# A change to a kernel

A Trainium2 kernel in raw Bass. Each change is traced through the code before it is run; then its result is given, and at the end why.

## The inputs

From the reference program:

~~~python
kernel_name = 'mk_flamingo_gated_d1_seqx_r4_0a0707'
~~~

The reference program's inputs, by name, type and shape:

~~~text
x: float32 [4, 1024, 256]
ctx_768: float32 [4, 154, 192]
mask_BxS2_bk0: bool [4, 154]
g_xattn: float32 [1]
g_ffn: float32 [1]
L0_xattn_W_q: float32 [256, 512]
L0_xattn_W_k: float32 [192, 512]
L0_xattn_W_v: float32 [192, 512]
L0_xattn_W_o: float32 [512, 256]
L0_xattn_b_o: float32 [256]
L0_ffn_gate_w: float32 [32, 256]
L0_ffn_e_bias: float32 [32]
L0_ffn_up_w: float32 [32, 128, 256]
L0_ffn_down_w: float32 [32, 256, 128]
L0_ffn_shared_up_w: float32 [512, 256]
L0_ffn_shared_down_w: float32 [256, 512]
~~~

## The kernel

This version passes the check below. Parts that the changes do not touch are left out, as marked.

~~~python
from contextlib import ExitStack
import concourse.bass as bass
from concourse import mybir
F32 = mybir.dt.float32
BF16 = mybir.dt.bfloat16
I32 = mybir.dt.int32
U32 = mybir.dt.uint32
U8 = mybir.dt.uint8
ALU = mybir.AluOpType
ACT = mybir.ActivationFunctionType
AX_X = mybir.AxisListType.X
P = 128
EPS = 1e-5
BIG = 3.0e38
RSQRT_MAGIC = 1597463007.0
ROUTED_SCALE = 2.5
N_TOK, D = 4096, 256
NB, J = 4, 154
NH, DH, INNER = 8, 64, 512
KC, MC = D // P, INNER // P
NE, NG, GE, TOPG, TOPK = 32, 8, 4, 4, 6
NT = N_TOK // P
TB = 4
NBLK = NT // TB
JP = 160
NCH = NH * JP // P
N_WIN = 8
BANK_H = (3, 2, 3)
BANK_0 = (0, 3, 5)
HALVES = ((0, 4), (1, 5), (2, 6), (3, 7))
REGION = N_TOK + P
N_TILES = 224
N_PAIRS = N_TILES // 2
DUMMY = NE * REGION
WIN = P + J + P
V_SIZE = N_WIN * P
V_AT = NT * D
K_AT = V_AT + NB * V_SIZE
PROB_AT = K_AT + MC * NB * J
Q_AT = PROB_AT + NCH * P
ATT_AT = Q_AT + MC * P
TAIL = NE * 512
RING_BANKS = (0, 1, 2, 3, 4, 5, 7)
FIRST_Q = 11
HEAD_ORDER = ((0, 0), (1, 1), (0, 1), (1, 2), (2, 2), (3, 3), (2, 3), (3, 4), (4, 5), (5, 6), (4, 6), (5, 7), (6, 7),
              (7, 8), (6, 8), (7, 9))
C_EYE, C_IOTA, C_BASE, C_TRI, C_CUM, C_TILE, C_EXP, C_SEG, C_PAD, C_DST = 0, 128, 160, 192, 320, 448, 672, 673, 674, 675
C_ALL = C_DST + TB * TOPK
PAUSE = 320
R_ID, R_W, R_TO, R_BASE, ROW = D, D + TOPK, D + 2 * TOPK, D + 3 * TOPK, D + 3 * TOPK + 2
GAP = 5
DVE_NORM = tuple(t for t in range(10, NT) if t % 4 in (2, 3))
ROW_0 = DUMMY - TOPK * N_TOK
SEG_END = (4, 8, 12, 16, 20, 24, 28, 30, 31, NT)
NSEG = len(SEG_END)
NTAB = -(-NSEG // 4)
TABLES = [(4 * a, min(4, NSEG - 4 * a) * NE) for a in range(NTAB)]
DONE = [-(-((TOPK * P * t + NE * (P - 1)) // P) // 2) for t in SEG_END[:-1]]
PART_LOAD = {DONE[g] + 4 + 3 * i: 4 * g + i for g in range(6) for i in range(4)}
PART_LOAD.update({DONE[6] + 4 + 2 * i: 24 + i for i in range(4)})
STORED = sum(p + 13 < N_PAIRS for p in PART_LOAD)
N_EARLY, N_LAST = len(PART_LOAD), NT - SEG_END[6]
SHARED_STEP = {2 + 5 * i: i for i in range(8 * (NBLK - GAP) - TB)}
def flamingo_block(nc, x, ctx_t, mask, g_xattn, g_ffn, w_q, w_k, w_v, w_o, b_o, gate_t, e_bias,
# ... lines 65 to 67 left out
    rows = nc.dram_tensor("routed_rows", [DUMMY + NE * P + P, ROW], F32, kind="Internal").ap()
    parts = nc.dram_tensor("token_parts", [TOPK * N_TOK + N_TILES * P, D], F32, kind="Internal").ap()
    part_tiles = parts[0:TOPK * N_TOK, :].rearrange("(t p k) d -> t p (k d)", p=P, k=TOPK)
    with ExitStack() as ctx:
        def sb(name, shape, dt):
            return ctx.enter_context(nc.sbuf_tensor(name, shape, dt))
        def sem(name):
            return ctx.enter_context(nc.semaphore(name))
        ps = ctx.enter_context(nc.psum_tensor("ps", [P, 8, 512], F32))
# ... lines 77 to 183 left out
        end_i = sb("end_i", [1, NE], I32)
        flat = hid[:, :, :, :].rearrange("p a s n -> p (a s n)")
        wk, wv, wq, wo = [flat[:, i * 1024:(i + 1) * 1024].rearrange("p (c n) -> p c n", c=n)
                          for i, n in enumerate((2, 2, KC, MC))]
        ctx_w = mid[:, 0:2 * NB * WIN].rearrange("p (c b w) -> p c b w", c=2, b=NB)
        s_x = [sem(f"x_loaded_{i}") for i in range(4)]
        s_wk = sem("key_weights_loaded")
        s_wv = sem("value_weights_loaded")
        s_ctx = [sem(f"context_loaded_{i}") for i in range(2)]
        s_wq = sem("query_output_weights_loaded")
        s_const = sem("constants_loaded")
        s_mrow = sem("mask_row_loaded")
        s_sh = sem("shared_weights_loaded")
        s_we = [sem(f"expert_weights_loaded_{i}") for i in range(3)]
        s_clr = sem("buffers_cleared")
        s_ready = sem("constants_ready")
        s_tanh = sem("tanh_ready")
        s_mask = sem("mask_row_ready")
        s_wos = sem("output_weights_scaled")
        s_xb = sem("output_bias_added")
        s_mp = sem("map_psum")
        s_ma = sem("map_saved_by_act")
        s_mv = sem("map_saved_by_dve")
        s_xn1 = sem("normed_1")
        s_x1p = sem("normed_1_t_psum")
        s_x1t = sem("normed_1_t")
        s_qp = sem("queries_psum")
        s_q = sem("queries")
        s_sc = sem("scores_psum")
        s_half = sem("bank_1_writes_of_row_half")
        s_max = sem("max_ready")
        s_exp = sem("exp_ready")
        s_rs = sem("sum_inverted")
        s_pn = sem("prob_ready")
        s_pnv = sem("prob_ready_by_dve")
        s_ptp = sem("prob_t_psum")
        s_pt = sem("prob_t")
        s_hp = sem("heads_out_t_psum")
        s_at = sem("heads_out_t")
        s_av = sem("attn_out_psum")
        s_x1 = sem("residual_ready")
        s_xn2 = sem("normed_2")
        s_x2p = sem("normed_2_t_psum")
        s_x2t = sem("normed_2_t")
        s_up = sem("shared_hidden_psum")
        s_relu = sem("shared_relu")
        s_h = sem("shared_hidden")
        s_dn = sem("shared_out_psum")
        s_acc = sem("shared_added")
        s_dn2 = sem("late_shared_out_psum")
        s_acc2 = sem("late_shared_added")
        s_lg = sem("logits_psum")
        s_le = sem("logits_exp")
        s_lt = sem("logits_exp_t_psum")
        s_sel = sem("selection_ready")
        s_rk = sem("rank_psum")
        s_rkr = sem("rank_taken")
        s_slot = sem("slots_ready")
        s_sca = [sem(f"rows_scattered_{i}") for i in range(3)]
        s_cnt = sem("counts_psum")
        s_til = sem("tiles_ready")
        s_cum = sem("tiles_cumulated_psum")
        s_pst = sem("tile_compare_ready")
        s_tab = sem("tile_table_psum")
        s_end = sem("expert_ends_ready")
        s_row = sem("tile_table_ready")
        s_zf = sem("padding_cleared")
# ... lines 251 to 267 left out
        def normed_blk(b):
            return norm_sets[b % 3 if b < NBLK - 1 else 3]
        def normed(t):
            return normed_blk(t // TB)[:, t % TB, :]
        block = ctx.enter_context(nc.Block())
        def map_groups():
            for b in range(0, NB, 2):
                for m in range(MC):
                    yield "k", b // 2, m
                for i in range(2):
                    for n in range(2):
                        yield "v", b + i, n
        groups = list(map_groups())
        def saved(eng, g):
            return (g + 2) // 2 if eng == 0 else (g + 1) // 2
        @block.sync
        def _(sp):
# ... lines 285 to 299 left out
            sp.dma_start(w_exp[:, 16:NE, :], w_moe[:, 16:NE, :]).then_inc(s_we[2], 16)
            sp.wait_ge(s_end, 1)
            regs = [[sp.alloc_register(f"sp_row_{i}_{j}") for j in range(4)] for i in range(4)]
            for q in range(NE // 4):
# ... lines 304 to 312 left out
            def load_rows(p):
                if p % 2 == 0:
                    sp.load(regs[p // 2 % 4], row_i[0:1, 2 * p:2 * p + 4])
                if p >= 6:
                    sp.wait_ge(s_xtp, p - 5)
                    sp.wait_ge(s_pick, (p - 6) // 2 + 1)
                for j in range(2):
                    at = sp.snap(regs[p // 2 % 4][p % 2 * 2 + j], min_val=0, max_val=DUMMY + NE * P)
                    sp.dma_start(ring[:, p % 6, j, :], rows[bass.ds(at, P), :]).then_inc(s_ld[p % 6], 16)
            def store(t):
                sp.wait_ge(s_fin, t + 1)
                sp.dma_start(out_tiles[t], x_all[:, t, :]).then_inc(s_st, 16)
# ... lines 325 to 329 left out
            for i in range(N_LAST):
                t = NT - N_LAST + i
                if t in SEG_END:
                    done = DONE[SEG_END.index(t) + 1] if t < SEG_END[-2] else N_PAIRS
                    for j in range(8):
                        sp.wait_ge(s_ys[j], 32 * -(-(done - j) // 8))
# ... lines 336 to 340 left out
        def _(pool):
# ... lines 342 to 354 left out
            def add_bias(t):
                if t % 8 == 0:
                    pool.wait_ge(s_x[t // 8], 16)
                nc.gpsimd.tensor_tensor(x_all[:, t, :], x_in[:, t, :], bias_o[:], ALU.add).then_inc(s_xb, 1)
# ... lines 359 to 361 left out
            def normalise(T):
                pool.wait_ge(s_rs, T + 1)
                p3 = prob[T % 3].rearrange("p (h j) -> p h j", h=NH)[:, :, 0:J]
                nc.gpsimd.tensor_tensor(p3, p3, rsum[:, T % 2, :].unsqueeze(2).broadcast_to([P, NH, J]),
                                        ALU.mult).then_inc(s_pn, 1)
            paused = [0]
            def pause():
                if paused[0]:
                    pool.wait_ge(s_pause, paused[0])
                else:
                    pool.wait_ge(s_xb, NT)
                paused[0] += 1
                nc.gpsimd.memset(bias_o[:].bitcast(BF16)[:, 0:PAUSE], 0.0).then_inc(s_pause, 1)
            def scatter(i):
                t, k = i // TOPK, i % TOPK
                if t % TB == 0 and k == 0:
                    pool.wait_ge(s_slot, t // TB + 1)
                nc.gpsimd.indirect_dma_start(
                    rows, bass.IndirectOffsetOnAxis(ap=slots[:, t, k:k + 1], axis=0), normed(t), None
                ).then_inc(s_sca[t // TB % 3], 16)
                pause()
# ... lines 383 to 398 left out
                for j in range(2):
                    nc.gpsimd.indirect_dma_start(
                        parts, bass.IndirectOffsetOnAxis(ap=place[:, p // 2 % 8, p % 2 * 2 + j:p % 2 * 2 + j + 1], axis=0),
                        y_sb[p % 8][:, j * D:(j + 1) * D], None,
                        bounds_check=bound, oob_is_err=False).then_inc(s_ys[p % 8], 16)
                    pause()
        @block.scalar
        def _(act):
            A = nc.scalar
            for b in range(0, NB, 2):
                for c in range(2):
                    act.dma_start(ctx_w[:, c, b:b + 2, P:P + J],
                                  ctx_t[:, c, b * J:(b + 2) * J].rearrange("p (b j) -> p b j", b=2)).then_inc(s_ctx[b // 2], 16)
            act.dma_start(gates[:, 0:1], g_xattn.partition_broadcast(P)).then_inc(s_const, 16)
            act.dma_start(gates[:, 1:2], g_ffn.partition_broadcast(P)).then_inc(s_const, 16)
            act.dma_start(cst[:], consts).then_inc(s_const, 16)
            act.dma_start(bias_o[:], b_o.partition_broadcast(P)).then_inc(s_const, 16)
            act.dma_start(bias_e[:], e_bias.partition_broadcast(P)).then_inc(s_const, 16)
            act.dma_start(gate_w[:], gate_t).then_inc(s_const, 16)
            act.dma_start(mask_u8, mask.rearrange("b j -> (b j)").partition_broadcast(P)).then_inc(s_mrow, 16)
            act.wait_ge(s_const, 16 * 6)
            A.activation(tanh_g[:], gates[:], ACT.Tanh).then_inc(s_tanh, 1)
            act.drain()
            def save_x1t(T):
                act.wait_ge(s_x1p, T + 1)
                A.activation(x1t[:, :, :].rearrange("p c n -> p (c n)"), ps[:, 6, 0:256], ACT.Copy).then_inc(s_x1t, 1)
            def save_q(T):
                act.wait_ge(s_qp, T + 1)
                A.activation(q_t[:, :, :].rearrange("p m n -> p (m n)"), ps[:, 6, :], ACT.Copy).then_inc(s_q, 1)
            for g, (kind, b, n) in enumerate(groups):
                if g % 2:
                    continue
                bank = RING_BANKS[g % 7]
                act.wait_ge(s_mp, g + 1)
                if g == FIRST_Q + 1:
                    save_x1t(0)
                if g == FIRST_Q + 3:
                    save_q(0)
                if g == 8:
                    act.wait_ge(s_wq, 32)
                    A.activation(wo, wo, ACT.Copy, scale=tanh_g[:, 0:1]).then_inc(s_wos, 1)
                if kind == "k":
                    A.activation(k_all[:, n, 2 * b * J:2 * (b + 1) * J], ps[:, bank, 0:2 * J], ACT.Copy,
                                 scale=DH ** -0.5).then_inc(s_ma, 1)
                else:
                    A.activation(v_all[b][:, 512 * n:512 * n + 512], ps[:, bank, :], ACT.Copy).then_inc(s_ma, 1)
            def exps(T, q):
                act.wait_ge(s_max, 3 * T + q + 1)
                if q == 0 and T >= 3:
                    act.wait_ge(s_ptp, 3 * T - 6)
                for i in range(BANK_H[q]):
                    h = BANK_0[q] + i
                    ins = A.activation(prob[T % 3][:, h * JP:h * JP + J], ps[:, q, i * J:(i + 1) * J], ACT.Exp,
                                       bias=nmax[:, T % 2, h:h + 1], accum_out=esum[:, T % 2, h:h + 1])
                ins.then_inc(s_exp, 1)
            def save_prob_t(T, g):
                act.wait_ge(s_ptp, 3 * T + g + 1)
                if g == 0 and T >= 1:
                    act.wait_ge(s_hp, T)
                n = 256 if g == 2 else 512
                A.activation(prob_t[:, 512 * g:512 * g + n], ps[:, 3 + g % 2, 0:n], ACT.Copy).then_inc(s_pt, 1)
            def save_heads(T):
                act.wait_ge(s_hp, T + 1)
                A.activation(att_t, ps[:, 7, :], ACT.Copy).then_inc(s_at, 1)
            def hidden(i, s):
                act.wait_ge(s_up, 4 * i + s + 1)
                if s == 0 and i >= 2:
                    act.wait_ge(s_dn, 2 * (i - 1))
                h = h_shared[i][:, s, :]
                A.activation(h, ps[:, s, :], ACT.Relu).then_inc(s_relu, 1)
                act.drain()
                A.activation(h, h, ACT.Square).then_inc(s_h, 1)
            def hidden_late(i, s):
                act.wait_ge(s_up, 4 * i + s + 1)
                if s == 0 and i == GAP:
                    act.wait_ge(s_dn, 2 * GAP)
                if s == 0 and i > GAP:
                    act.wait_ge(s_dn2, 4 * (i - GAP))
                h = h_late[:, s, :]
                A.activation(h, ps[:, 4, :], ACT.Relu).then_inc(s_relu, 1)
                act.drain()
                A.activation(h, h, ACT.Square).then_inc(s_h, 1)
            def save_x2t(b, j):
                act.wait_ge(s_x2p, 2 * b + j + 1)
                if b == NBLK - 1:
                    act.wait_ge(s_av, NT)
                A.activation(x2t[b][:, :, 256 * j:256 * j + 256].rearrange("p c (t n) -> p c t n", t=2),
                             ps[:, 5 - j, :].rearrange("p (t c n) -> p c t n", t=2, c=KC), ACT.Copy).then_inc(s_x2t, 1)
            def logits_exp(b):
                act.wait_ge(s_lg, b + 1)
                if b >= 1:
                    act.wait_ge(s_lt, b)
                A.activation(exp_t[:], ps[:, 5, 0:P], ACT.Exp, scale=-1.0).then_inc(s_le, 1)
            for T in range(NT + 3):
                if T >= 3:
                    save_heads(T - 3)
                if T + 1 < NT:
                    save_x1t(T + 1)
                if 2 <= T < NT + 2:
                    save_prob_t(T - 2, 0)
                if T < NT:
                    exps(T, 0)
                if T % 4 == 3 and T >= 7:
                    save_x2t((T - 7) // 4, 0)
                    save_x2t((T - 7) // 4, 1)
                if T < NT:
                    exps(T, 1)
                    exps(T, 2)
                if T + 1 < NT:
                    save_q(T + 1)
                if 2 <= T < NT + 2:
                    save_prob_t(T - 2, 1)
                    save_prob_t(T - 2, 2)
                if T % 4 == 3 and T >= 7:
                    logits_exp((T - 7) // 4)
            act.wait_ge(s_av, NT)
            for i in range(2):
                for s in range(4):
                    hidden(i, s)
            save_x2t(7, 0)
            save_x2t(7, 1)
            logits_exp(7)
            for i in range(2, GAP):
                for s in range(4):
                    hidden(i, s)
            def save_rows_t(p):
                act.wait_ge(s_xtp, p + 1)
                A.activation(xt[:, p % 2, :], ps[:, p % 2, :], ACT.Copy).then_inc(s_xts, 1)
            regs = [[act.alloc_register(f"act_exp_{i}_{j}") for j in range(4)] for i in range(2)]
            def copy_up(p):
                if p == 0:
                    act.wait_ge(s_row, 1)
                    for i in range(3):
                        act.wait_ge(s_we[i], 16)
                if p % 2 == 0:
                    act.load(regs[p // 2 % 2], exp_i[0:1, 2 * p:2 * p + 4])
                for j in range(2):
                    e = act.snap(regs[p // 2 % 2][p % 2 * 2 + j], min_val=0, max_val=NE - 1)
                    ins = A.activation(w_up[p % 2][:, j, :], w_exp[:, bass.ds(e, 1), 0:256].rearrange("p a n -> p (a n)"), ACT.Copy)
                ins.then_inc(s_ewu, 1)
            def save_out(p):
                act.wait_ge(s_edn, p + 1)
                act.wait_ge(s_pick, p // 2 + 1)
                if p >= 8:
                    act.wait_ge(s_ys[p % 8], 32 * (p // 8))
                for j in range(2):
                    ins = A.activation(y_sb[p % 8][:, j * D:(j + 1) * D], ps[:, 6, j * D:(j + 1) * D], ACT.Copy,
                                       scale=pair_w[:, p // 2 % 8, j, 0:1])
                ins.then_inc(s_ey[0], 1)
            def load_parts(t):
                if t in (0, *SEG_END):
                    done = DONE[(0, *SEG_END).index(t)]
                    for i in range(8):
                        act.wait_ge(s_ys[i], 32 * -(-(done - i) // 8))
                if t == 0:
                    act.wait_ge(s_dn, 2 * GAP)
                if t >= 3:
                    act.wait_ge(s_fin, t - 2)
                act.dma_start(parts_sb[t % 3].rearrange("p k d -> p (k d)"), part_tiles[t]).then_inc(s_pl[t % 3], 16)
# ... lines 558 to 574 left out
        def _(dve):
            V = nc.vector
            def newton(var, y, a, half, tmp):
                V.tensor_scalar(a, var, EPS, None, ALU.add)
                V.tensor_scalar(half, var, EPS, -0.5, ALU.add, ALU.mult)
                dve.drain()
                V.tensor_scalar(tmp.bitcast(I32), a.bitcast(I32), 1, None, ALU.logical_shift_right)
                dve.drain()
                V.tensor_scalar(y.bitcast(I32), tmp.bitcast(I32), -1.0, RSQRT_MAGIC, ALU.mult, ALU.add)
                dve.drain()
                for _ in range(3):
                    V.tensor_tensor(a, y, y, ALU.mult)
                    dve.drain()
                    V.tensor_tensor(a, a, half, ALU.mult)
                    dve.drain()
                    V.scalar_tensor_tensor(y, a, 1.5, y, ALU.add, ALU.mult)
                    dve.drain()
            dve.wait_ge(s_const, 16 * 6)
            dve.wait_ge(s_tanh, 1)
            dve.wait_ge(s_mrow, 16)
            V.tensor_scalar(mask_bf[:].rearrange("p b j -> p (b j)"), mask_u8, -1.0, BIG / DH, ALU.add, ALU.mult).then_inc(s_mask, 1)
            V.tensor_copy(tri_bf[:], cst[:, C_TRI:C_TRI + P])
            V.tensor_scalar(bias_o[:], bias_o[:], tanh_g[:, 0:1], None, ALU.mult)
            dve.wait_ge(s_clr, 1)
            V.memset(pad_row[:, R_BASE:R_BASE + 1], 1.0).then_inc(s_ready, 1)
            def stats(t):
                dve.wait_ge(s_x[t // 8], 16)
                for i in range(2):
                    V.bn_stats(st1[:, t % 4 + i, :], x_in[:, t + i, :])
                dve.drain()
                for i in range(2):
                    V.bn_aggr(mv1[:, t + i, :], st1[:, t % 4 + i, :])
            def norm_in_scale(a, b):
                dve.drain()
                n = slice(a, b)
                newton(mv1[:, n, 1], rstd1[:, n], nwt[:, 0, n], nwt[:, 1, n], nwt[:, 2, n])
            def norm_in(T):
                if T >= 2:
                    dve.wait_ge(s_x1p, T - 1)
                V.tensor_scalar(x_n1[:, T % 2, :], x_in[:, T, :], mv1[:, T, 0:1], rstd1[:, T:T + 1],
                                ALU.subtract, ALU.mult).then_inc(s_xn1, 1)
            for g, (kind, b, n) in enumerate(groups):
                if g % 2 == 0:
                    continue
                bank = RING_BANKS[g % 7]
                dve.wait_ge(s_mp, g + 1)
                if kind == "k":
                    V.tensor_scalar(k_all[:, n, 2 * b * J:2 * (b + 1) * J], ps[:, bank, 0:2 * J], DH ** -0.5, None,
                                    ALU.mult).then_inc(s_mv, 1)
                else:
                    V.tensor_copy(v_all[b][:, 512 * n:512 * n + 512], ps[:, bank, :]).then_inc(s_mv, 1)
                if g == 3:
                    stats(0)
                    stats(2)
                    norm_in_scale(0, 4)
                    norm_in(0)
                    norm_in(1)
                if g == 11:
                    stats(4)
                    stats(6)
                    norm_in_scale(4, 8)
            def maxima(T, q):
                dve.wait_ge(s_sc, 3 * T + q + 1)
                h, n = BANK_0[q], BANK_H[q]
                V.tensor_reduce(nmax[:, T % 2, h:h + n], ps[:, q, 0:n * J].rearrange("p (a j) -> p a j", a=n),
                                op=ALU.max, axis=AX_X, negate=True).then_inc(s_max, 1)
            def invert(T):
                dve.wait_ge(s_exp, 3 * T + 3)
                V.reciprocal(rsum[:, T % 2, :], esum[:, T % 2, :]).then_inc(s_rs, 1)
            def normalise(T):
                p3 = prob[T % 3].rearrange("p (h j) -> p h j", h=NH)[:, :, 0:J]
                V.tensor_tensor(p3, p3, rsum[:, T % 2, :].unsqueeze(2).broadcast_to([P, NH, J]), ALU.mult).then_inc(s_pnv, 1)
            def residual(T):
                dve.wait_ge(s_av, T + 1)
                dve.wait_ge(s_xb, T + 1)
                V.tensor_tensor(x_all[:, T, :], ps[:, 7, 0:D], x_all[:, T, :], ALU.add).then_inc(s_x1, 1)
                dve.drain()
                V.bn_stats(st2[:], x_all[:, T, :])
                dve.drain()
                V.bn_aggr(mv2[:, T % (2 * TB), :], st2[:])
            def norm_out(b):
                mv, y = mv2[:, b % 2 * TB:(b % 2 + 1) * TB, :], rstd2[:]
                a, half, tmp = [nwt[:, i, 0:TB] for i in range(3)]
                r, w = normed_blk(max(b - 1, 0)), weight[:]
                dve.drain()
                V.tensor_scalar(a, mv[:, :, 1], EPS, None, ALU.add)
                V.tensor_scalar(half, mv[:, :, 1], EPS, -0.5, ALU.add, ALU.mult)
# ... lines 662 to 671 left out
                if b >= 1:
                    V.tensor_scalar(total[:], total[:], 1e-20, None, ALU.add)
                dve.drain()
                V.tensor_tensor(a, y, y, ALU.mult)
                if b >= 1:
                    V.reciprocal(total[:], total[:])
                dve.drain()
                V.tensor_tensor(a, a, half, ALU.mult)
                if b >= 1:
                    V.tensor_scalar(total[:], total[:], tanh_g[:, 1:2], ROUTED_SCALE, ALU.mult, ALU.mult)
                dve.drain()
                V.scalar_tensor_tensor(y, a, 1.5, y, ALU.add, ALU.mult)
                if b >= 1:
                    V.tensor_tensor(r[:, :, R_W:R_W + TOPK], w, total[:].unsqueeze(2).broadcast_to([P, TB, TOPK]),
                                    ALU.mult).then_inc(s_slot, 1)
                dve.drain()
                for _ in range(2):
                    V.tensor_tensor(a, y, y, ALU.mult)
                    dve.drain()
                    V.tensor_tensor(a, a, half, ALU.mult)
                    dve.drain()
                    V.scalar_tensor_tensor(y, a, 1.5, y, ALU.add, ALU.mult)
                    dve.drain()
                if 3 <= b < NBLK - 1:
                    dve.wait_ge(s_x2p, 2 * (b - 2))
                    dve.wait_ge(s_sca[b % 3], 16 * 24 * (b // 3))
                for i in range(TB):
                    T = TB * b + i
                    V.tensor_scalar(normed(T)[:, 0:D], x_all[:, T, :], mv[:, i, 0:1], rstd2[:, i:i + 1],
                                    ALU.subtract, ALU.mult).then_inc(s_xn2, 1)
            def add_shared(i, h):
                dve.wait_ge(s_dn, 2 * i + h + 1)
                x2 = x_all[:, TB * i + 2 * h:TB * i + 2 * h + 2, :].rearrange("p t d -> p (t d)")
                V.scalar_tensor_tensor(x2, ps[:, 6 + h, :], tanh_g[:, 1:2], x2, ALU.mult, ALU.add).then_inc(s_acc, 1)
            def add_late(t):
                dve.wait_ge(s_dn2, t - TB * GAP + 1)
                V.scalar_tensor_tensor(x_all[:, t, :], ps[:, 5, t % 2 * D:(t % 2 + 1) * D], tanh_g[:, 1:2], x_all[:, t, :],
                                       ALU.mult, ALU.add).then_inc(s_acc2, 1)
            first, other, low, chosen = [grp[:, i, :, :] for i in range(4)]
            def router_groups(b):
                dve.wait_ge(s_lt, b + 1)
                V.tensor_scalar(score[:].rearrange("p t e -> p (t e)"), ps[:, 5, 0:P], 1.0, None, ALU.add)
                dve.drain()
                V.reciprocal(score[:], score[:])
                dve.drain()
                V.tensor_tensor(biased[:], score[:], bias_e[:].unsqueeze(1).broadcast_to([P, TB, NE]), ALU.add)
                dve.drain()
                V.tensor_tensor(mx[:], biased[:, :, 0:NE:2], biased[:, :, 1:NE:2], ALU.max)
                V.tensor_tensor(mn[:], biased[:, :, 0:NE:2], biased[:, :, 1:NE:2], ALU.min)
# ... lines 721 to 840 left out
            dve.wait_ge(s_cnt, 1)
            V.scalar_tensor_tensor(end_i[:], ps[0:1, 4, 32:32 + NE], -1.0, base_e[0:1, :], ALU.add, ALU.add).then_inc(s_end, 1)
            V.tensor_scalar(tiles_i, ps[:, 4, 0:4 * NTAB], float(P - 1), None, ALU.add)
            dve.drain()
# ... lines 845 to 891 left out
            def relu_square(p):
                dve.wait_ge(s_eup, p + 1)
                h, r = ps[:, 2 + p % 2, 0:256], relu[p % 2]
                V.tensor_scalar(r, h, 0.0, None, ALU.max)
                dve.drain()
                V.scalar_tensor_tensor(h_t[:, p % 2, :], h, 0.0, r, ALU.max, ALU.mult).then_inc(s_eht, 1)
            def save_out(p):
                dve.wait_ge(s_edn, p + 1)
                if p >= 8:
                    dve.wait_ge(s_ys[p % 8], 32 * (p // 8))
                w = pair_w[:, p // 2 % 8, 2:4, 0]
                V.tensor_tensor(y_sb[p % 8].rearrange("p (j d) -> p j d", j=2),
                                ps[:, 7, :].rearrange("p (j d) -> p j d", j=2),
                                w.unsqueeze(2).broadcast_to([P, 2, D]), ALU.mult).then_inc(s_ey[1], 1)
            def add_parts(t, step):
                g = parts_sb[t % 3]
                if step == 0:
                    dve.wait_ge(s_pl[t % 3], 16 * (t // 3 + 1))
                    V.tensor_tensor(g[:, 0:3, :], g[:, 0:3, :], g[:, 3:6, :], ALU.add)
                elif step == 1:
                    V.tensor_tensor(g[:, 0, :], g[:, 0, :], g[:, 1, :], ALU.add)
                    V.tensor_tensor(x_all[:, t, :], x_all[:, t, :], g[:, 2, :], ALU.add)
                else:
                    V.tensor_tensor(x_all[:, t, :], x_all[:, t, :], g[:, 0, :], ALU.add).then_inc(s_fin, 1)
            pick_rows(0)
# ... lines 917 to 935 left out
                add_late(t)
            dve.drain()
            for t in range(NT - N_LAST, NT):
                g = sums[:, t - NT + N_LAST, :, :]
                dve.wait_ge(s_pl2[t - NT + N_LAST], 16)
                V.tensor_tensor(g[:, 0, :], g[:, 0, :], g[:, 1, :], ALU.add)
                dve.drain()
                V.tensor_tensor(x_all[:, t, :], x_all[:, t, :], g[:, 0, :], ALU.add)
                dve.drain()
                dve.wait_ge(s_pp, t - NT + N_LAST + 1)
                V.tensor_tensor(x_all[:, t, :], ps[:, t % 4, 0:D], x_all[:, t, :], ALU.add).then_inc(s_fin, 1)
        @block.tensor
        def _(pe):
            M = nc.tensor.matmul
            pe.wait_ge(s_clr, 1)
            pe.wait_ge(s_wk, 16)
            def normed_1_t(T):
                pe.wait_ge(s_xn1, T + 1)
                if T == 0:
                    pe.wait_ge(s_ready, 1)
                else:
                    pe.wait_ge(s_q, T)
                for c in range(KC):
                    ins = nc.tensor.transpose(ps[:, 6, c * P:(c + 1) * P], x_n1[:, T % 2, c * P:(c + 1) * P], ident)
                ins.then_inc(s_x1p, 1)
            def queries(T):
                pe.wait_ge(s_x1t, T + 1)
                for m in range(MC):
                    for c in range(KC):
                        ins = M(ps[:, 6, m * P:(m + 1) * P], wq[:, c, m * P:(m + 1) * P], x1t[:, c, :],
                                start=c == 0, stop=c == KC - 1, skip_group_check=True)
                ins.then_inc(s_qp, 1)
            for g, (kind, b, n) in enumerate(groups):
                bank = RING_BANKS[g % 7]
                if g >= 7:
                    pe.wait_ge((s_ma, s_mv)[(g - 7) % 2], saved((g - 7) % 2, g - 7))
                if kind == "k":
                    if n == 0:
                        pe.wait_ge(s_ctx[b], 32)
                    for c in range(2):
                        ins = M(ps[:, bank, 0:2 * J], wk[:, c, n * P:(n + 1) * P], ctx_w[:, c, 2 * b:2 * b + 2, P:P + J],
                                start=c == 0, stop=c == 1)
                else:
                    if b == 0 and n == 0:
                        pe.wait_ge(s_wv, 16)
                    for w in range(4 * n, 4 * n + 4):
                        h, ch = w // 2, (w + 1) // 2
                        win = P + ch * P - h * JP
                        for c in range(2):
                            ins = M(ps[:, bank, w % 4 * P:(w % 4 + 1) * P], ctx_w[:, c, b, win:win + P],
                                    wv[:, c, :].rearrange("p (g n) -> p g n", g=2)[:, :, h * DH:(h + 1) * DH],
                                    start=c == 0, stop=c == 1, skip_group_check=True)
                ins.then_inc(s_mp, 1)
                if g == FIRST_Q:
                    normed_1_t(0)
                if g == FIRST_Q + 2:
                    pe.wait_ge(s_wq, 32)
                    queries(0)
            normed_1_t(1)
            pe.wait_ge(s_ma, saved(0, len(groups) - 1))
            pe.wait_ge(s_mv, saved(1, len(groups) - 1))
            pe.wait_ge(s_mask, 1)
            def bank_free(T, q):
                if T >= 1:
                    pe.wait_ge(s_exp, 3 * T - 2 + q)
            def mask_row(b, q):
                r = slice(DH, 2 * DH) if q == 2 else slice(0, DH)
                return M(ps[:, q, 0:BANK_H[q] * J].rearrange("p (h j) -> p h j", j=J), ones_bf[r, :],
                         mask_bf[r, b:b + 1, :].broadcast_to([DH, BANK_H[q], J]), start=True, stop=False,
                         skip_group_check=True)
            def head(b, m, half):
                h = HALVES[m][half]
                q = 0 if h < BANK_0[1] else 1 if h < BANK_0[2] else 2
                r = slice(half * DH, (half + 1) * DH)
                at = (h - BANK_0[q]) * J
                return M(ps[:, q, at:at + J], q_t[r, m, :], k_all[r, m, b * J:(b + 1) * J], start=False, stop=True,
                         skip_group_check=True)
            def scores(T):
                b = T // (NT // NB)
                pe.wait_ge(s_q, T + 1)
                bank_free(T, 1)
                mask_row(b, 1).then_inc(s_half, 1)
                bank_free(T, 2)
                mask_row(b, 2)
                mask_row(b, 0)
                head(b, 0, 0)
                pe.wait_ge(s_half, 2 * T + 1)
                head(b, 0, 1).then_inc(s_half, 1)
                head(b, 1, 0)
                head(b, 1, 1)
                head(b, 2, 0).then_inc(s_sc, 1)
                head(b, 2, 1)
                pe.wait_ge(s_half, 2 * T + 2)
                head(b, 3, 0).then_inc(s_sc, 1)
                head(b, 3, 1).then_inc(s_sc, 1)
            def probs_t(T, g):
                if g == 0:
                    early = len([t for t in DVE_NORM if t <= T])
                    if T in DVE_NORM:
                        pe.wait_ge(s_pnv, early)
                    else:
                        pe.wait_ge(s_pn, T + 1 - early)
                    if T >= 1:
                        pe.wait_ge(s_pt, 3 * T)
                elif g == 1:
                    if T >= 5:
                        pe.wait_ge(s_x2t, 2 * ((T - 1) // TB))
                else:
                    pe.wait_ge(s_pt, 3 * T + 1)
                for c in range(4 * g, min(4 * g + 4, NCH)):
                    ins = nc.tensor.transpose(ps[:, (3, 4, 3)[g], c % 4 * P:(c % 4 + 1) * P],
                                              prob[T % 3][:, c * P:(c + 1) * P], ident)
                ins.then_inc(s_ptp, 1)
            def heads_out(T):
                b = T // (NT // NB)
                if T >= 1:
                    pe.wait_ge(s_x1, T)
                for i, (h, c) in enumerate(HEAD_ORDER):
                    if i in (0, 7, 13):
                        pe.wait_ge(s_pt, 3 * T + (0, 7, 13).index(i) + 1)
                    at = (h % 4 + c % 5) * P + h // 4 * DH
                    ins = M(ps[h % 2 * DH:(h % 2 + 1) * DH, 7, h // 2 * P:(h // 2 + 1) * P], v_all[b][:, at:at + DH],
                            prob_t[:, c * P:(c + 1) * P], start=c * P <= h * JP, stop=(c + 1) * P >= h * JP + J,
                            skip_group_check=True)
                ins.then_inc(s_hp, 1)
            def attn_out(T):
                pe.wait_ge(s_at, T + 1)
                if T == 0:
                    pe.wait_ge(s_wos, 1)
                for m in range(MC):
                    ins = M(ps[:, 7, 0:D], att_t[:, m * P:(m + 1) * P], wo[:, m, :], start=m == 0, stop=m == MC - 1,
                            skip_group_check=True)
                ins.then_inc(s_av, 1)
            def normed_2_t(b, j):
                pe.wait_ge(s_xn2, TB * b + 2 * j + 2)
                if j == 1:
                    pe.wait_ge(s_pt, 3 * min(TB * b + 5, NT))
                elif b >= 1:
                    pe.wait_ge(s_rkr, b)
                for i in range(2):
                    T = TB * b + 2 * j + i
                    for c in range(KC):
                        ins = nc.tensor.transpose(ps[:, 5 - j, i * 256 + c * P:i * 256 + (c + 1) * P],
                                                  normed(T)[:, c * P:(c + 1) * P], ident)
                ins.then_inc(s_x2p, 1)
            def logits(b):
                pe.wait_ge(s_x2t, 2 * b + 2)
                for c in range(KC):
                    for i in range(TB):
                        ins = M(ps[i * NE:(i + 1) * NE, 5, 0:P], gate_w[:, c, :], x2t[b][:, c, i * P:(i + 1) * P],
                                start=c == 0, stop=c == KC - 1, skip_group_check=True)
                ins.then_inc(s_lg, 1)
            def logits_t(b):
                pe.wait_ge(s_le, b + 1)
                nc.tensor.transpose(ps[:, 5, 0:P], exp_t[:], ident).then_inc(s_lt, 1)
            def ranks(b):
                pe.wait_ge(s_sel, b + 1)
                if b >= 1:
                    pe.wait_ge(s_slot, b)
                o = ps[:, 5, 0:P].rearrange("p (t e) -> p t e", t=TB)
                M(o, tri_bf[:], sel[:], start=True, stop=False, skip_group_check=True)
                M(o, ones_bf[:], live.unsqueeze(1).broadcast_to([P, TB, NE]), start=False, stop=False, skip_group_check=True)
                for i in range(TB - 1):
                    ins = M(o[:, i + 1:TB, :], ones_bf[:], sel[:, i:i + 1, :].broadcast_to([P, TB - 1 - i, NE]),
                            start=False, stop=i == TB - 2, skip_group_check=True)
                ins.then_inc(s_rk, 1)
            def up(i, s):
                if i == 0 and s == 0:
                    pe.wait_ge(s_sh, 16)
# ... lines 1105 to 1114 left out
            def down(i, h):
                if h == 0:
                    pe.wait_ge(s_h, 4 * i + 4)
                if i == 0:
                    pe.wait_ge((s_q, s_x1)[h], NT)
                else:
                    pe.wait_ge(s_acc, 2 * i - 1 + h)
                for t in (2 * h, 2 * h + 1):
                    for s in range(4):
                        ins = M(ps[:, 6 + h, t % 2 * D:(t % 2 + 1) * D], h_shared[i][:, s, t * P:(t + 1) * P], down_sh[:, s, :],
                                start=s == 0, stop=s == 3, skip_group_check=True)
                ins.then_inc(s_dn, 1)
            def up_late(i, s):
                if s == 0:
                    pe.wait_ge(s_x2t, 2 * i + 2)
                pe.wait_ge(s_relu, 4 * i + s)
                for c in range(KC):
                    ins = M(ps[:, 4, :], up_sh[:, c, s, :], x2t[i][:, c, :], start=c == 0, stop=c == KC - 1)
                ins.then_inc(s_up, 1)
            def down_late(t):
                if t % TB == 0:
                    pe.wait_ge(s_h, t + TB)
                if t > TB * GAP:
                    pe.wait_ge(s_acc2, t - TB * GAP)
                for s in range(4):
                    ins = M(ps[:, 5, t % 2 * D:(t % 2 + 1) * D], h_late[:, s, t % TB * P:(t % TB + 1) * P], down_sh[:, s, :],
                            start=s == 0, stop=s == 3, skip_group_check=True)
                ins.then_inc(s_dn2, 1)
            for T in range(NT + 3):
                if T < NT:
                    scores(T)
                elif T == NT + 1:
                    for s in range(3):
                        up(0, s)
                elif T == NT + 2:
                    up(0, 3)
                if 2 <= T < NT + 2:
                    probs_t(T - 2, 0)
                if T % 4 == 1 and T >= 9:
                    ranks((T - 9) // 4)
                if T % 4 == 3 and T >= 7:
                    normed_2_t((T - 7) // 4, 0)
                    normed_2_t((T - 7) // 4, 1)
                if T >= 3:
                    attn_out(T - 3)
                if T + 1 < NT:
                    queries(T + 1)
                if 2 <= T < NT + 2:
                    probs_t(T - 2, 1)
                    probs_t(T - 2, 2)
                if T % 4 == 3 and T >= 7:
                    logits((T - 7) // 4)
                if 2 <= T < NT + 2:
                    heads_out(T - 2)
                if T % 4 == 3 and T >= 7:
                    logits_t((T - 7) // 4)
                if T + 2 < NT:
                    normed_1_t(T + 2)
            for s in range(4):
                up(1, s)
            down(0, 0)
            normed_2_t(7, 0)
            normed_2_t(7, 1)
            down(0, 1)
            logits(7)
            up(2, 0)
            logits_t(7)
            up(2, 1)
            up(2, 2)
            up(2, 3)
            down(1, 0)
            ranks(7)
            down(1, 1)
            pe.wait_ge(s_slot, NBLK)
            for a, (s, n) in enumerate(TABLES):
# ... lines 1190 to 1223 left out
            def rows_t(p):
                pe.wait_ge(s_ld[p % 6], 32 * (p // 6 + 1))
                if p == 0:
                    pe.wait_ge(s_relu, 4 * GAP)
                for j in range(2):
                    for c in range(KC):
                        ins = nc.tensor.transpose(ps[:, p % 2, j * 256 + c * P:j * 256 + (c + 1) * P],
                                                  ring[:, p % 6, j, c * P:(c + 1) * P], ident)
                ins.then_inc(s_xtp, 1)
            def expert(p, j):
                return pe.snap(regs[p // 2 % 2][p % 2 * 2 + j], min_val=0, max_val=NE - 1)
            def expert_up(p):
                pe.wait_ge(s_xts, p + 1)
                pe.wait_ge(s_ewu, p + 1)
                for j in range(2):
                    for c in range(KC):
                        ins = M(ps[:, 2 + p % 2, j * P:(j + 1) * P], w_up[p % 2][:, j, c * P:(c + 1) * P],
                                xt[:, p % 2, j * 256 + c * P:j * 256 + (c + 1) * P],
                                start=c == 0, stop=c == KC - 1, skip_group_check=True)
                ins.then_inc(s_eup, 1)
# ... lines 1244 to 1259 left out
            for p in range(N_PAIRS + 1):
# ... lines 1261 to 1266 left out
                if p in SHARED_STEP:
                    i, s = GAP + SHARED_STEP[p] // 8, SHARED_STEP[p] % 8
                    if s < 4:
                        up_late(i, s)
                    else:
                        down_late(TB * i + s - 4)
            for t in range(NT - TB, NT):
# ... lines 1274 to 1279 left out
_INS = ["x", "ctx_t", "mask", "g_xattn", "g_ffn", "w_q", "w_k", "w_v", "w_o", "b_o", "gate_t", "e_bias",
        "w_sh", "w_moe", "consts"]
def kernel(x, ctx_768, mask_BxS2_bk0, g_xattn, g_ffn, L0_xattn_W_q, L0_xattn_W_k, L0_xattn_W_v, L0_xattn_W_o,
# ... lines 1283 to 1290 left out
    def by_rows(a, chunks):
        a = np.asarray(a, f32)
        full = np.zeros((chunks * P, a.shape[1]), f32)
        full[:a.shape[0]] = a
        return full.reshape(chunks, P, -1).transpose(1, 0, 2)
    def by_halves(a):
        a = np.asarray(a, f32)
        return a.reshape(a.shape[0], NH, DH)[:, [h for pair in HALVES for h in pair], :].reshape(a.shape[0], -1)
    up, down = np.asarray(L0_ffn_up_w), np.asarray(L0_ffn_down_w)
    ups = up.transpose(2, 0, 1).reshape(KC, P, NE, P).transpose(1, 2, 0, 3).reshape(P, NE, 2 * P)
# ... lines 1301 to 1329 left out
    for name in _INS:
        a = np.ascontiguousarray(arrays[name])
        feeds[f"in_{name}"] = a
        args.append(nc.dram_tensor(f"in_{name}", a.shape, mybir.dt.from_np(a.dtype), kind="ExternalInput").ap())
    out = nc.dram_tensor("out", arrays["x"].shape, F32, kind="ExternalOutput").ap()
# ... lines 1335 to 1338 left out
~~~

## The check

Each version is built for the chip and then run in the instruction-level simulator with its race detector on. The run must end, and the outputs must be finite and agree with the reference within bounds. A version can fail by a data race, a semaphore race, a deadlock, NaN or inf, wrong values, a read of memory that it has not written, or a refusal by the build. The simulator fills memory that was never written with NaN and refuses most reads of bytes that still belong to an earlier tile.

## Change 1, to the kernel above

~~~diff
--- before.py
+++ after.py
@@ -205,20 +205,19 @@
         s_ma = sem("map_saved_by_act")
         s_mv = sem("map_saved_by_dve")
         s_xn1 = sem("normed_1")
-        s_x1p = sem("normed_1_t_psum")
+        s_hx = sem("heads_out_and_normed_1_t_psum")
         s_x1t = sem("normed_1_t")
         s_qp = sem("queries_psum")
         s_q = sem("queries")
         s_sc = sem("scores_psum")
-        s_half = sem("bank_1_writes_of_row_half")
+        s_half = sem("bank_1_writes_of_upper_rows")
         s_max = sem("max_ready")
         s_exp = sem("exp_ready")
         s_rs = sem("sum_inverted")
         s_pn = sem("prob_ready")
         s_pnv = sem("prob_ready_by_dve")
-        s_ptp = sem("prob_t_psum")
+        s_ptp = sem("prob_t_first_and_rest_psum")
         s_pt = sem("prob_t")
-        s_hp = sem("heads_out_t_psum")
         s_at = sem("heads_out_t")
         s_av = sem("attn_out_psum")
         s_x1 = sem("residual_ready")
@@ -420,7 +419,7 @@
             A.activation(tanh_g[:], gates[:], ACT.Tanh).then_inc(s_tanh, 1)
             act.drain()
             def save_x1t(T):
-                act.wait_ge(s_x1p, T + 1)
+                act.wait_ge(s_hx, T + 1)
                 A.activation(x1t[:, :, :].rearrange("p c n -> p (c n)"), ps[:, 6, 0:256], ACT.Copy).then_inc(s_x1t, 1)
             def save_q(T):
                 act.wait_ge(s_qp, T + 1)
@@ -445,20 +444,21 @@
             def exps(T, q):
                 act.wait_ge(s_max, 3 * T + q + 1)
                 if q == 0 and T >= 3:
-                    act.wait_ge(s_ptp, 3 * T - 6)
+                    act.wait_ge(s_ptp, 2 * T - 4)
                 for i in range(BANK_H[q]):
                     h = BANK_0[q] + i
                     ins = A.activation(prob[T % 3][:, h * JP:h * JP + J], ps[:, q, i * J:(i + 1) * J], ACT.Exp,
                                        bias=nmax[:, T % 2, h:h + 1], accum_out=esum[:, T % 2, h:h + 1])
                 ins.then_inc(s_exp, 1)
             def save_prob_t(T, g):
-                act.wait_ge(s_ptp, 3 * T + g + 1)
+                if g <= 1:
+                    act.wait_ge(s_ptp, 2 * T + g + 1)
                 if g == 0 and T >= 1:
-                    act.wait_ge(s_hp, T)
+                    act.wait_ge(s_hx, T + 4)
                 n = 256 if g == 2 else 512
                 A.activation(prob_t[:, 512 * g:512 * g + n], ps[:, 3 + g % 2, 0:n], ACT.Copy).then_inc(s_pt, 1)
             def save_heads(T):
-                act.wait_ge(s_hp, T + 1)
+                act.wait_ge(s_hx, T + 5)
                 A.activation(att_t, ps[:, 7, :], ACT.Copy).then_inc(s_at, 1)
             def hidden(i, s):
                 act.wait_ge(s_up, 4 * i + s + 1)
@@ -479,7 +479,7 @@
                 act.drain()
                 A.activation(h, h, ACT.Square).then_inc(s_h, 1)
             def save_x2t(b, j):
-                act.wait_ge(s_x2p, 2 * b + j + 1)
+                act.wait_ge(s_x2p, b + 1)
                 if b == NBLK - 1:
                     act.wait_ge(s_av, NT)
                 A.activation(x2t[b][:, :, 256 * j:256 * j + 256].rearrange("p c (t n) -> p c t n", t=2),
@@ -504,11 +504,11 @@
                 if T < NT:
                     exps(T, 1)
                     exps(T, 2)
-                if T + 1 < NT:
-                    save_q(T + 1)
                 if 2 <= T < NT + 2:
                     save_prob_t(T - 2, 1)
                     save_prob_t(T - 2, 2)
+                if T + 1 < NT:
+                    save_q(T + 1)
                 if T % 4 == 3 and T >= 7:
                     logits_exp((T - 7) // 4)
             act.wait_ge(s_av, NT)
@@ -610,7 +610,7 @@
                 newton(mv1[:, n, 1], rstd1[:, n], nwt[:, 0, n], nwt[:, 1, n], nwt[:, 2, n])
             def norm_in(T):
                 if T >= 2:
-                    dve.wait_ge(s_x1p, T - 1)
+                    dve.wait_ge(s_hx, T - 1)
                 V.tensor_scalar(x_n1[:, T % 2, :], x_in[:, T, :], mv1[:, T, 0:1], rstd1[:, T:T + 1],
                                 ALU.subtract, ALU.mult).then_inc(s_xn1, 1)
             for g, (kind, b, n) in enumerate(groups):
@@ -634,7 +634,8 @@
                     stats(6)
                     norm_in_scale(4, 8)
             def maxima(T, q):
-                dve.wait_ge(s_sc, 3 * T + q + 1)
+                if q == 0:
+                    dve.wait_ge(s_sc, T + 1)
                 h, n = BANK_0[q], BANK_H[q]
                 V.tensor_reduce(nmax[:, T % 2, h:h + n], ps[:, q, 0:n * J].rearrange("p (a j) -> p a j", a=n),
                                 op=ALU.max, axis=AX_X, negate=True).then_inc(s_max, 1)
@@ -693,7 +694,7 @@
                     V.scalar_tensor_tensor(y, a, 1.5, y, ALU.add, ALU.mult)
                     dve.drain()
                 if 3 <= b < NBLK - 1:
-                    dve.wait_ge(s_x2p, 2 * (b - 2))
+                    dve.wait_ge(s_x2p, b - 2)
                     dve.wait_ge(s_sca[b % 3], 16 * 24 * (b // 3))
                 for i in range(TB):
                     T = TB * b + i
@@ -957,7 +958,7 @@
                     pe.wait_ge(s_q, T)
                 for c in range(KC):
                     ins = nc.tensor.transpose(ps[:, 6, c * P:(c + 1) * P], x_n1[:, T % 2, c * P:(c + 1) * P], ident)
-                ins.then_inc(s_x1p, 1)
+                ins.then_inc(s_hx, 1)
             def queries(T):
                 pe.wait_ge(s_x1t, T + 1)
                 for m in range(MC):
@@ -999,7 +1000,7 @@
                 if T >= 1:
                     pe.wait_ge(s_exp, 3 * T - 2 + q)
             def mask_row(b, q):
-                r = slice(DH, 2 * DH) if q == 2 else slice(0, DH)
+                r = slice(0, DH) if q == 0 else slice(DH, 2 * DH)
                 return M(ps[:, q, 0:BANK_H[q] * J].rearrange("p (h j) -> p h j", j=J), ones_bf[r, :],
                          mask_bf[r, b:b + 1, :].broadcast_to([DH, BANK_H[q], J]), start=True, stop=False,
                          skip_group_check=True)
@@ -1014,20 +1015,18 @@
                 b = T // (NT // NB)
                 pe.wait_ge(s_q, T + 1)
                 bank_free(T, 1)
-                mask_row(b, 1).then_inc(s_half, 1)
+                mask_row(b, 1)
                 bank_free(T, 2)
+                mask_row(b, 0)
                 mask_row(b, 2)
-                mask_row(b, 0)
                 head(b, 0, 0)
-                pe.wait_ge(s_half, 2 * T + 1)
                 head(b, 0, 1).then_inc(s_half, 1)
-                head(b, 1, 0)
-                head(b, 1, 1)
-                head(b, 2, 0).then_inc(s_sc, 1)
-                head(b, 2, 1)
-                pe.wait_ge(s_half, 2 * T + 2)
+                for m in (1, 2):
+                    head(b, m, 0)
+                    head(b, m, 1)
+                head(b, 3, 1)
+                pe.wait_ge(s_half, T + 1)
                 head(b, 3, 0).then_inc(s_sc, 1)
-                head(b, 3, 1).then_inc(s_sc, 1)
             def probs_t(T, g):
                 if g == 0:
                     early = len([t for t in DVE_NORM if t <= T])
@@ -1045,7 +1044,8 @@
                 for c in range(4 * g, min(4 * g + 4, NCH)):
                     ins = nc.tensor.transpose(ps[:, (3, 4, 3)[g], c % 4 * P:(c % 4 + 1) * P],
                                               prob[T % 3][:, c * P:(c + 1) * P], ident)
-                ins.then_inc(s_ptp, 1)
+                if g != 1:
+                    ins.then_inc(s_ptp, 1)
             def heads_out(T):
                 b = T // (NT // NB)
                 if T >= 1:
@@ -1057,7 +1057,8 @@
                     ins = M(ps[h % 2 * DH:(h % 2 + 1) * DH, 7, h // 2 * P:(h // 2 + 1) * P], v_all[b][:, at:at + DH],
                             prob_t[:, c * P:(c + 1) * P], start=c * P <= h * JP, stop=(c + 1) * P >= h * JP + J,
                             skip_group_check=True)
-                ins.then_inc(s_hp, 1)
+                if T + 4 >= NT:
+                    ins.then_inc(s_hx, 1)
             def attn_out(T):
                 pe.wait_ge(s_at, T + 1)
                 if T == 0:
@@ -1077,7 +1078,8 @@
                     for c in range(KC):
                         ins = nc.tensor.transpose(ps[:, 5 - j, i * 256 + c * P:i * 256 + (c + 1) * P],
                                                   normed(T)[:, c * P:(c + 1) * P], ident)
-                ins.then_inc(s_x2p, 1)
+                if j == 1:
+                    ins.then_inc(s_x2p, 1)
             def logits(b):
                 pe.wait_ge(s_x2t, 2 * b + 2)
                 for c in range(KC):
@@ -1157,11 +1159,11 @@
                     normed_2_t((T - 7) // 4, 1)
                 if T >= 3:
                     attn_out(T - 3)
-                if T + 1 < NT:
-                    queries(T + 1)
                 if 2 <= T < NT + 2:
                     probs_t(T - 2, 1)
                     probs_t(T - 2, 2)
+                if T + 1 < NT:
+                    queries(T + 1)
                 if T % 4 == 3 and T >= 7:
                     logits((T - 7) // 4)
                 if 2 <= T < NT + 2:
~~~

### Trace

1. The hunks in order.
 - Semaphores: `s_x1p` and `s_hp` become one `s_hx`; `s_half`, `s_ptp` are renamed in text only.
 - ACT `save_x1t`: waits `s_hx` T+1 (bank 6).
 - ACT `exps`: `s_ptp` threshold 3T-6 becomes 2T-4 (`prob[T % 3]`).
 - ACT `save_prob_t`: waits `s_ptp` 2T+g+1 for g of 0 and 1, none for g of 2; `s_hx` T+4 replaces `s_hp` T (banks 3, 4, `prob_t`). `save_heads` waits `s_hx` T+5 (bank 7).
 - ACT `save_x2t`: waits `s_x2p` b+1 (banks 5, 4).
 - ACT loop: `save_q(T + 1)` moves behind `save_prob_t` 1 and 2.
 - DVE `norm_in`: `s_hx` T-1. `maxima`: one wait, `s_sc` T+1 at q 0. `norm_out`: `s_x2p` b-2.
 - PE: `normed_1_t` increments `s_hx`; the bank 1 mask uses rows 64 to 127; `scores` is reordered with one `s_half` and one `s_sc` increment per T; `probs_t` increments for g 0 and 2; `heads_out` increments `s_hx` only for T of 28 or more; `normed_2_t` increments for j 1 only; `queries` moves behind `probs_t` 1 and 2.

2. The `s_hx` count. Can a `normed_1_t` increment stand in for a `heads_out` completion? `heads_out(T)` runs in PE iteration T+2, followed there by `normed_1_t(T + 4)` while T+4 < 32. The increments 1 to 32 are `normed_1_t(0)` to `(31)`.
 - T=0: `save_heads(0)` wants 5, which is `normed_1_t(4)`, issued after `heads_out(0)` in iteration 2.
 - T=15: wants 20, `normed_1_t(19)`, iteration 17, after `heads_out(15)`.
 - T=27: wants 32, `normed_1_t(31)`, iteration 29, after `heads_out(27)`.
 - T=28: iteration 30 has no `normed_1_t(32)`, so `heads_out(28)` makes 33 = 28+5. T=31 makes 36.
 The Trainium skill states that matmuls start and complete in program order on the tensor engine, so a later increment covers earlier matmuls. The count means what each wait needs.

3. The lower users of `s_hx`. `save_x1t(T)` wants T+1 with T at most 31, so 32, reached before any `heads_out` increment. `norm_in(31)` wants 30, `normed_1_t(29)`, the last reader of `x_n1` slot 1. `save_prob_t(T, 0)` wants T+4: T=1 gives 5, after `heads_out(0)`; T=28 gives 32, after `heads_out(27)`; T=29 gives 33, `heads_out(28)`; T=31 gives 35, `heads_out(30)`. So `prob_t` is not overwritten under a reader.

4. Does the later signal close a cycle? ACT iteration T: `save_heads(T - 3)` wants T+2, which is `normed_1_t(T + 1)` in PE iteration T-1. That waits `s_q` T+1, given by `save_q(T)` in ACT iteration T-1, and `s_xn1` T+2. The DVE order is left out, but on the PE `normed_1_t(T + 1)` already stood before `attn_out(T - 3)` in iteration T, and ACT's `save_x1t(T + 1)` already needed it; so no DVE step waiting on `attn_out` gains a new dependency. No cycle.

5. `s_ptp`. Two per T: 2T+1 after group 0, 2T+2 after group 2. `save_prob_t(T, 1)` wants 2T+2, so group 1 in bank 4 and group 2 in bank 3 are both done, and the g 2 save needs nothing more. Could the g 1 save wait for a group 2 that waits for it? `pe.wait_ge(s_pt, 3 * T + 1)` needs only the g 0 save, earlier on ACT. `exps` wants 2T-4: for T=3 it is 2, all of `probs_t(0)`; for T=31 it is 58, all of `probs_t(28)`. `prob[T % 3]` is free.

6. The moved `queries` and `save_q`. On PE in iteration T, `probs_t(T-2, 1)` may wait `s_x2t` 2*((T-3)//4). At T=7 that is 2, from `save_x2t(0, ·)` in ACT iteration 7, behind `exps(7, 0)`; this needs `scores(7)`, earlier on PE, and `normed_2_t(0, ·)`, also earlier. Nothing there wants `queries(8)`. `heads_out` still follows `queries`, and ACT's prob saves no longer sit behind `save_q`. `q_t` is overwritten by `save_q(T + 1)` after `s_qp` T+2, whose matmuls follow `scores(T)` on PE. `x1t` is rewritten only after `normed_1_t(T + 1)`, which waited `s_q` T+1. Bank 6: `queries(T + 1)` waits `s_x1t` T+2; `normed_1_t(T + 2)` waits `s_q` T+2. Closed.

7. `scores` and row tiles. The Trainium skill's PSUM page says two TensorE writes from different row tiles into one bank must be kept apart by software. Bank 0 takes heads 0, 1, 2, all rows 0 to 63, and its mask has the same rows. Bank 2 takes 5, 6, 7, all upper rows, with an upper mask. Bank 1: mask upper, head 4 (`head(b, 0, 1)`) upper, head 3 (`head(b, 3, 0)`) lower. Only head 3 changes tile, and `pe.wait_ge(s_half, T + 1)` stands before it; the increment is on head 4, one per T, so 1 at T=0 and 32 at T=31. The mask before head 4 is in the same tile and completes before it. The next mask in bank 1 waits `s_exp` 3T-1, after head 3 was read. `mask_row(b, 0)` follows `bank_free(T, 2)`, which covers bank 0. Operand rows of `ones_bf` and `mask_bf` 64 to 127 were already used for q 2. Start flags are unchanged: each mask is first in its bank.

8. One `s_sc` for three banks. Head 7 (upper, bank 2) is issued just before head 3 (lower, bank 1), and only head 3 signals. Could head 7 land later? The tensor-engine page states for packed tiles that matmuls finish in issue order and that one increment on the last tile is sound. The earlier code counted `s_sc` across `head(b, 3, 0)` and `head(b, 3, 1)` in different tiles on the same premise. `maxima(T, 1)` and `(T, 2)` follow `maxima(T, 0)` on the DVE, since `s_max` 3T+q+1 requires q order. The wait for the whole of `scores(T)` adds no cycle: its waits are `s_q`, `s_exp` of T-1, and its own `s_half`.

9. `s_x2p`. One per block, after j 1. `save_x2t(b, 0)` now waits for j 1 too; `normed_2_t(b, 1)` waits `s_pt` 3*(4b+5), from ACT iteration 4b+6, before the save in 4b+7. For b=7 it is 96, from iteration 33, before the tail save. DVE `b - 2` means blocks 0 to b-3 are transposed, the former owners of the `b % 3` set.

10. Left-out lines: the DVE and Pool loops, part of `up` and part of `norm_out` are not printed; whether any names a removed semaphore cannot be seen, and no fault rests on it.

11. Weighing: no fault follows from the printed lines. The riskiest new access is `maxima(T, 2)` reading bank 2 on a signal from another row tile, closed by `head(b, 3, 0).then_inc(s_sc, 1)` being issued last on a queue that completes in order. Next is the `heads_out` signal carried by `normed_1_t(T + 4)`, closed by `if T + 4 >= NT:`. The forecast is a pass.

Verdict before the run: it passes the check (chance of passing: 86 in 100).

### Result

The version passed the check. It also gave the right result on a Trainium2 chip.

## Why change 1 passed

A near version read memory that it had not written, or went out of bounds:

~~~text
RuntimeError: Attempt to read data for sbuf tensor end_i (id: 69) accessed memory that's uninitialized
~~~

From that version to this one:

~~~diff
--- before.py
+++ after.py
@@ -206,5 +206,5 @@
         s_mv = sem("map_saved_by_dve")
         s_xn1 = sem("normed_1")
-        s_end = sem("heads_out_and_normed_1_t_psum")
+        s_hx = sem("heads_out_and_normed_1_t_psum")
         s_x1t = sem("normed_1_t")
         s_qp = sem("queries_psum")
@@ -420,5 +420,5 @@
             act.drain()
             def save_x1t(T):
-                act.wait_ge(s_end, T + 1)
+                act.wait_ge(s_hx, T + 1)
                 A.activation(x1t[:, :, :].rearrange("p c n -> p (c n)"), ps[:, 6, 0:256], ACT.Copy).then_inc(s_x1t, 1)
             def save_q(T):
@@ -455,9 +455,9 @@
                     act.wait_ge(s_ptp, 2 * T + g + 1)
                 if g == 0 and T >= 1:
-                    act.wait_ge(s_end, T + 4)
+                    act.wait_ge(s_hx, T + 4)
                 n = 256 if g == 2 else 512
                 A.activation(prob_t[:, 512 * g:512 * g + n], ps[:, 3 + g % 2, 0:n], ACT.Copy).then_inc(s_pt, 1)
             def save_heads(T):
-                act.wait_ge(s_end, T + 5)
+                act.wait_ge(s_hx, T + 5)
                 A.activation(att_t, ps[:, 7, :], ACT.Copy).then_inc(s_at, 1)
             def hidden(i, s):
@@ -611,5 +611,5 @@
             def norm_in(T):
                 if T >= 2:
-                    dve.wait_ge(s_end, T - 1)
+                    dve.wait_ge(s_hx, T - 1)
                 V.tensor_scalar(x_n1[:, T % 2, :], x_in[:, T, :], mv1[:, T, 0:1], rstd1[:, T:T + 1],
                                 ALU.subtract, ALU.mult).then_inc(s_xn1, 1)
@@ -959,5 +959,5 @@
                 for c in range(KC):
                     ins = nc.tensor.transpose(ps[:, 6, c * P:(c + 1) * P], x_n1[:, T % 2, c * P:(c + 1) * P], ident)
-                ins.then_inc(s_end, 1)
+                ins.then_inc(s_hx, 1)
             def queries(T):
                 pe.wait_ge(s_x1t, T + 1)
@@ -1059,5 +1059,5 @@
                             skip_group_check=True)
                 if T + 4 >= NT:
-                    ins.then_inc(s_end, 1)
+                    ins.then_inc(s_hx, 1)
             def attn_out(T):
                 pe.wait_ge(s_at, T + 1)
~~~

The merged count could most easily break through its name. In the near version the new semaphore was bound as `s_end = sem("heads_out_and_normed_1_t_psum")`, while the code further down already has `s_end = sem("expert_ends_ready")`. The later assignment wins before any engine block runs, so `ins.then_inc(s_end, 1)` in `normed_1_t` raised the semaphore meant for the expert ends.

`sp.wait_ge(s_end, 1)` could then pass after `normed_1_t(0)`, long before the DVE writes `end_i` with `.then_inc(s_end, 1)` after `dve.wait_ge(s_cnt, 1)`. The message names `end_i` as uninitialized. The reader is likely the SP loop behind that wait, whose body is left out. The rule is Python name binding, from the code.

`s_hx = sem("heads_out_and_normed_1_t_psum")` is bound once in the printed lines, so `s_end` again has only the DVE increment among them.

The count itself holds because `normed_1_t(T + 4)` follows `heads_out(T)` on the PE, and the Trainium skill's tensor-engine page says matmuls complete in program order. `if T + 4 >= NT:` supplies increments 33 to 36 for T of 28 to 31.

The trace in hindsight. The forecast was right. Steps 2 and 3 decided it, with the merged count traced from 5 at T=0 to 36 at T=31; steps 7 and 8 carried the reordered scores. The trace never tested whether the new name `s_hx` is bound elsewhere, which is where the near version failed. Step 8 took the DVE order of `maxima` from the ACT waits, and step 4 reasoned around the left-out DVE loop. Step 10 left open whether hidden lines name a removed semaphore; the run that passed meets no such failure. The result on a Trainium2 chip also came out right.

To carry over. When a change merges semaphores under a new Python name, search the whole function for another binding of that name, besides matching each wait's threshold to the last increment it must cover.
